# A change to a kernel

A Trainium2 kernel in Tile. Each change is traced through the code before it is run; then its result is given, and at the end why.

## The inputs

From the reference program:

~~~python
kernel_name = 'mk_cond_resid_d4_seqx_r4_e2dbf8'
~~~

The reference program's inputs, by name, type and shape:

~~~text
x: float32 [64, 64, 512]
itok_B_1_198: int32 [64]
itok_Bx257_0_4111: int32 [64, 257]
itok_B_37_3939: int32 [64]
itok_B_0_15: int32 [64]
itok_B_0_6: int32 [64]
L0_cond_weights: float32 [200, 64, 64]
L1_cond_Wq: float32 [512, 512]
L1_cond_Wk: float32 [256, 512]
L1_cond_Wv: float32 [256, 512]
L1_cond_Wo: float32 [512, 512]
L1_cond_q_norm_scale: float32 [64]
L1_cond_k_norm_scale: float32 [64]
L1_cond_k_blocks: float32 [4112, 4, 16, 64]
L1_cond_v_blocks: float32 [4112, 4, 16, 64]
L2_cond_W: float32 [16, 512, 512]
L2_cond_b: float32 [16, 512]
L3_cond_W: float32 [512, 512]
L3_cond_A: float32 [8, 16, 512]
L3_cond_Bm: float32 [8, 512, 16]
L3_cond_scalings: float32 [8]
~~~

## The kernel

This version passes the check below.

~~~python
from collections import deque
from contextlib import ExitStack, nullcontext
import numpy as np
import concourse.bass as bass
import concourse.tile as tile
from concourse import mybir
from concourse.masks import make_identity
from concourse._compat import with_exitstack
F32 = mybir.dt.float32
F16 = mybir.dt.float16
I32 = mybir.dt.int32
AF = mybir.ActivationFunctionType
ALU = mybir.AluOpType
AX = mybir.AxisListType
PSUM = bass.MemoryType.PSUM
DRAM = bass.MemoryType.DRAM
NB, T, D = 64, 64, 512
NPAIR = NB // 2
G, HD, BLOCK, NBLK = 4, 64, 16, 257
NKB = 4112
NW = 21
WIN = NW * BLOCK
NT3 = 3
TS = WIN // NT3
MOFF = 270
TWO_PI = 6.283185307179586
PI_LO = 3.1415925
C1 = 6.28125
C2 = float(np.float32(np.frombuffer(np.uint32(np.frombuffer(np.float32(TWO_PI - C1).tobytes(), np.uint32)[0] & 0xFFFFF000).tobytes(), np.float32)[0]))
C3 = float(TWO_PI - C1 - C2)
MAGIC = 12582912.0
WS = 64.0
def bc(ap, n, axis):
    a = ap.unsqueeze(axis)
    shape = list(a.shape)
    shape[axis] = n
    return a.to_broadcast(shape)
@with_exitstack
def body(ctx, tc, x, kvc, wq, wkv, wo, w3, at, bt, w2, b2, l0w, btwin, irow, icol, frow, fcol,
         c_lat, c_mask, out):
    nc = tc.nc
    V, S, P, PE = nc.vector, nc.scalar, nc.gpsimd, nc.tensor
    def pool(name, bufs, **kw):
        return ctx.enter_context(tc.tile_pool(name=name, bufs=bufs, **kw))
    const = pool("const", 1)
    dram = pool("dram", 1, space=DRAM)
    ps = {n: pool("ps_" + n, k, space=PSUM) for n, k in (("m", 3), ("q", 1), ("s", 1), ("p", 2), ("o", 1))}
    kvp = pool("kvp", 3)
    nr = pool("nr", 2)
    a2 = pool("a2", 2)
    vbuf = [const.tile([TS, 2, NT3, G, HD + 1], F16, name=f"v{j}") for j in range(3)]
    for t in vbuf:
        P.memset(t[:, 0, :, :, HD:], 1.0)
        P.memset(t[:, 1, :, :, HD:], 0.0)
    x1d = dram.tile([NPAIR * 128, 1024], F16, name="x1d")
    kvnew = dram.tile([NB * T, D], F32, name="kvnew")
    wblb = dram.tile([128, 3], F32, name="wblb")
    blkb = dram.tile([NB, NW], F32, name="blkb")
    ident = const.tile([128, 128], F32, name="ident")
    make_identity(nc, ident)
    cosT = const.tile([128, NPAIR, 32], F32, name="cosT")
    sinT = const.tile([128, NPAIR, 32], F32, name="sinT")
    base_i = const.tile([TS, NT3, NB], I32, name="base_i")
    over_i = const.tile([TS, NB, NT3], I32, name="over_i")
    moff = const.tile([1, NB], I32, name="moff")
    sel = const.tile([128, NB], F32, name="sel")
    biasT = const.tile([128, 4, NB], F32, name="biasT")
    ints = const.tile([128, 4, NB], I32, name="ints")
    cond, eids, kvl, aid = (ints[:, i, :] for i in range(4))
    qs_b = const.tile([128, 3, 32], F32, name="qs_b")
    ks_b = const.tile([128, 3, 32], F32, name="ks_b")
    w_q = const.tile([128, 2, 4, 512], F16, name="w_q")
    w_o = const.tile([128, 2, 4, 512], F16, name="w_o")
    w_3 = const.tile([128, 2, 4, 512], F16, name="w_3")
    a_t = const.tile([128, 2, 4, 128], F16, name="a_t")
    b_t = const.tile([128, 2, 512], F16, name="b_t")
    def split(dst_h, dst_l, src):
        S.copy(dst_h, src)
        V.tensor_tensor(dst_l, src, dst_h, ALU.subtract)
    def mm3(pst, lhs, rhs, n, start=True, stop=True):
        seq = [(c, a, b) for c in range(n) for a, b in ((0, 0), (0, 1), (1, 0))]
        for i, (c, a, b) in enumerate(seq):
            PE.matmul(pst, lhsT=lhs(a, c), rhs=rhs(b, c), start=start and i == 0,
                      stop=stop and i == len(seq) - 1)
    def rope_tabs(sc, pr, pl):
        ta = pl.tile([128, 2, 32], F32, name="ta", tag="ta")
        tb = pl.tile([128, 2, 32], F32, name="tb", tag="tb")
        P.tensor_tensor(tb[:, 0, :], sinT[:, pr], sc[:, 2, :], ALU.mult)
        P.tensor_tensor(tb[:, 1, :], sinT[:, pr], sc[:, 0, :], ALU.mult)
        P.tensor_tensor(ta, bc(cosT[:, pr], 2, 1), sc[:, 0:2, :], ALU.mult)
        return ta, tb
    def norm_rope(dst, src, nh, tabs, pl):
        d3 = dst.rearrange("p (h d) -> p h d", h=nh)
        s4 = src.rearrange("p (h a d) -> p h a d", h=nh, a=2)
        d4 = dst.rearrange("p (h a d) -> p h a d", h=nh, a=2)
        ta, tb = tabs
        sq = pl.tile([128, nh, 64], F32, name="sq", tag="sq")
        S.activation(sq.rearrange("p h d -> p (h d)"), src, AF.Square)
        rot = pl.tile([128, nh, 2, 32], F32, name="rot", tag="rot")
        P.tensor_tensor(rot, s4[:, :, ::-1, :], bc(tb, nh, 1), ALU.mult)
        st = pl.tile([128, 3, nh], F32, name="st", tag="st")
        ss, ri, t2 = st[:, 0], st[:, 1], st[:, 2]
        yield
        V.tensor_reduce(ss, sq, AX.X, ALU.add)
        V.tensor_scalar(ss, ss, 64.0e-6, None, ALU.add)
        S.activation(ri, ss, AF.Ln)
        S.activation(ri, ri, AF.Exp, scale=-0.5)
        yield
        V.tensor_tensor(d4, s4, bc(ta, nh, 1), ALU.mult)
        V.scalar_tensor_tensor(t2, ri, -0.5, ri, ALU.mult, ALU.mult)
        yield
        V.tensor_tensor(t2, t2, ss, ALU.mult)
        V.tensor_tensor(d4, d4, rot, ALU.add)
        yield
        V.scalar_tensor_tensor(ri, t2, 1.5, ri, ALU.add, ALU.mult)
        yield
        V.tensor_tensor(d3, d3, bc(ri, 64, 2), ALU.mult)
    dyn, kvs = [], {}
    def dyn_load(t, src, idx, hi):
        with (tc.issue_after(dyn[-1].ins) if dyn else nullcontext()):
            v = nc.sync.value_load(idx, min_val=0, max_val=hi)
        dyn.append(nc.sync.dma_start(out=t, in_=src(v)))
    def load_base(b):
        kv = kvs[b] = kvp.tile([TS, NT3, 512], F32, name="kv", tag="kv")
        for t in range(NT3):
            P.indirect_dma_start(out=kv[:, t, :], out_offset=None, in_=kvc,
                                 in_offset=bass.IndirectOffsetOnAxis(ap=base_i[:, t, b:b + 1], axis=0))
    def load_over(b):
        for t in range(NT3):
            P.indirect_dma_start(out=kvs[b][:, t, :], out_offset=None, in_=kvnew,
                                 in_offset=bass.IndirectOffsetOnAxis(ap=over_i[:, b, t:t + 1], axis=0),
                                 bounds_check=NB * T - 1, oob_is_err=False)
    with tc.tile_pool(name="wkv", bufs=1) as wkvp, tc.tile_pool(name="p1", bufs=3) as p1, \
            tc.tile_pool(name="pro", bufs=1) as pro, tc.tile_pool(name="prw", bufs=1) as prw, \
            tc.tile_pool(name="stg", bufs=1) as stg:
        w_kv = wkvp.tile([128, 2, 4, 512], F16, name="w_kv")
        def iota(t, pattern, base, cm):
            P.iota(t, pattern=pattern, base=base, channel_multiplier=cm, allow_small_or_imprecise_dtypes=True)
        def weight(dst, src, nm, diag=False):
            for c in range(0, 4, 2):
                n = src.shape[-1]
                t = stg.tile([128, 2, n], F32, name=nm, tag="wstage")
                nc.sync.dma_start(out=t, in_=src[:, c:c + 2, :])
                yield
                if diag:
                    for k in range(2):
                        sl = t[:, k, (c + k) * 128:(c + k + 1) * 128]
                        P.tensor_tensor(sl, sl, ident, ALU.add)
                S.activation(dst[:, 0, c:c + 2], t, AF.Copy, scale=WS)
                V.scalar_tensor_tensor(dst[:, 1, c:c + 2], t, WS, dst[:, 0, c:c + 2], ALU.mult, ALU.subtract)
                yield
        gens, kvns, xts, x1s, w0s = {}, {}, {}, {}, {}
        wz = [pro.tile([128, 128], F32, name=f"wz{j}") for j in range(3)]
        for t in wz:
            P.memset(t, 0.0)
        tcol = pro.tile([128, 1], F32, name="tcol")
        for j in range(2):
            iota(tcol[j * 64:(j + 1) * 64, :], [[0, 1]], 0, 1)
        hpi = pro.tile([128, 1], F32, name="hpi")
        P.memset(hpi, TWO_PI / 4)
        def ph_load(pr):
            xt = xts[pr] = p1.tile([128, D], F32, name="xt", tag="xt", bufs=5)
            nc.sync.dma_start(out=xt, in_=x[pr * 128:(pr + 1) * 128, :])
            w0 = w0s[pr] = p1.tile([128, 64], F32, name="w0", tag="w0", bufs=5)
            P.indirect_dma_start(out=w0, out_offset=None, in_=l0w,
                                 in_offset=bass.IndirectOffsetOnAxis(ap=l0i[:, pr:pr + 1], axis=0))
        nc.sync.dma_start(out=ints.rearrange("p i b -> p (i b)"), in_=irow.to_broadcast([128, 4 * NB]))
        frt = pro.tile([128, 160], F32, name="frt")
        nc.scalar.dma_start(out=frt, in_=frow.to_broadcast([128, 160]))
        def by_half(dst, src, op, operand):
            for j in range(2):
                sl = slice(j * 64, (j + 1) * 64)
                op(dst[sl, :], src[sl, :].rearrange("p (a two) -> p a two", two=2)[:, :, j], operand[sl, :])
        l0f = pro.tile([128, NPAIR], F32, name="l0f")
        by_half(l0f, cond, lambda d, i, t: V.tensor_scalar(d, i, 64.0, t, ALU.mult, ALU.add), tcol)
        l0i = pro.tile([128, NPAIR], I32, name="l0i")
        V.tensor_copy(l0i, l0f)
        ph_load(0)
        wk = weight(w_kv, wkv.rearrange("(c p) n -> p c n", p=128), "t_kv")
        next(wk)
        ph_load(1)
        fc = pro.tile([128, 53], F32, name="fc")
        nc.scalar.dma_start(out=fc, in_=fcol)
        ict = pro.tile([128, 4], I32, name="ict")
        nc.scalar.dma_start(out=ict, in_=icol)
        posf = pro.tile([128, NPAIR], F32, name="posf")
        by_half(posf, kvl, lambda d, i, t: V.tensor_scalar(d, i, t, None, ALU.add), tcol)
        ang = prw.tile([128, NPAIR, 32], F32, name="ang", tag="z")
        V.tensor_tensor(ang, bc(posf, 32, 2), bc(frt[:, 128:160], NPAIR, 1), ALU.mult)
        trn = prw.tile([128, NPAIR, 32], F32, name="trn", tag="gm")
        V.tensor_scalar(trn, ang, 1.0 / TWO_PI, MAGIC, ALU.mult, ALU.add)
        V.tensor_scalar(trn, trn, MAGIC, None, ALU.subtract)
        for cst in (C1, C2, C3):
            V.scalar_tensor_tensor(ang, trn, -cst, ang, ALU.mult, ALU.add)
        V.tensor_scalar(ang, ang, PI_LO, -PI_LO, ALU.min, ALU.max)
        S.activation(sinT, ang, AF.Sin)
        S.activation(trn, ang, AF.Abs)
        sin2 = S.activation(cosT, trn, AF.Sin, scale=-1.0, bias=hpi)
        with tc.issue_after(sin2.ins):
            S.preload_act_table_set("natural_log_exp_and_others")
        for i, t in enumerate((qs_b, ks_b)):
            V.tensor_scalar(t[:, 0:2, :].rearrange("p a d -> p (a d)"), frt[:, i * 64:(i + 1) * 64], 1.0, 8.0,
                            ALU.add, ALU.mult)
            V.tensor_scalar(t[:, 2, :], t[:, 1, :], -1.0, None, ALU.mult)
        def side():
            def window(src_i, n, nm):
                sbi = pro.tile([128, n], I32, name="sbi" + nm)
                pf = pro.tile([128, n], F32, name="pf" + nm)
                V.tensor_copy(pf, src_i)
                V.tensor_scalar(sbi, pf, -255.0, 0.0, ALU.add, ALU.max)
                V.tensor_scalar(sbi, sbi, 4, None, ALU.arith_shift_right)
                sbf = pro.tile([128, n], F32, name="sbf" + nm)
                V.tensor_copy(sbf, sbi)
                return pf, sbf
            pfb, sbb = window(kvl, NB, "b")
            delta = pro.tile([1, NB], F32, name="delta")
            V.scalar_tensor_tensor(delta, sbb[0:1, :], -16.0, pfb[0:1, :], ALU.mult, ALU.add)
            V.tensor_scalar(moff, delta, -1.0, float(MOFF), ALU.mult, ALU.add)
            yield
            kv2_i = ict[:, 2:3]
            b257, i2c, bcol, cw = fc[:, 0:1], fc[:, 1:2], fc[:, 2:3], fc[:, 3:51]
            pf2, sb2 = window(kv2_i, 1, "p")
            gi = pro.tile([128, 2], I32, name="gi")
            V.tensor_tensor(gi[:, 0:1], sb2, b257, ALU.add)
            slot_i = pro.tile([128, 1], I32, name="slot_i")
            V.tensor_scalar(slot_i, kv2_i, 4, None, ALU.arith_shift_right)
            slot_f = pro.tile([128, 1], F32, name="slot_f")
            V.tensor_copy(slot_f, slot_i)
            rof = pro.tile([128, 1], F32, name="rof")
            V.scalar_tensor_tensor(rof, slot_f, -16.0, pf2, ALU.mult, ALU.add)
            V.tensor_tensor(slot_f, slot_f, i2c, ALU.add)
            V.tensor_tensor(gi[:, 1:2], slot_f, b257, ALU.add)
            blk_i = pro.tile([NB, NW], I32, name="blk_i")
            wrb_i = pro.tile([128, NW], I32, name="wrb_i")
            P.indirect_dma_start(out=blk_i, out_offset=None, in_=btwin,
                                 in_offset=bass.IndirectOffsetOnAxis(ap=gi[0:NB, 0:1], axis=0))
            P.indirect_dma_start(out=wrb_i, out_offset=None, in_=btwin,
                                 in_offset=bass.IndirectOffsetOnAxis(ap=gi[:, 1:2], axis=0))
            yield
            yield
            blkf = pro.tile([NB, NW], F32, name="blkf")
            V.tensor_copy(blkf, blk_i)
            rowid = pro.tile([NB, NW, BLOCK], F32, name="rowid")
            offr = pro.tile([NB, BLOCK], F32, name="offr")
            iota(offr, [[1, BLOCK]], 0, 0)
            V.scalar_tensor_tensor(rowid, bc(blkf, BLOCK, 2), 16.0, bc(offr, NW, 1), ALU.mult, ALU.add)
            bps = ps["o"].tile([TS, NT3, NB], F32, name="bps", tag="o")
            for t in range(NT3):
                PE.transpose(bps[:, t, :], rowid[:, t * 7:(t + 1) * 7, :].rearrange("b j o -> b (j o)"),
                             ident[:NB, :NB])
            V.tensor_copy(base_i, bps)
            yield
            wbl = pro.tile([128, 3], F32, name="wbl")
            V.tensor_copy(wbl, wrb_i[:, 0:5:2])
            nc.scalar.dma_start(out=wblb, in_=wbl)
            nc.scalar.dma_start(out=blkb, in_=blkf)
            code = pro.tile([128, 3, BLOCK], F32, name="code")
            codef = code.rearrange("p i o -> p (i o)")
            tloc = pro.tile([128, 48], F32, name="tloc")
            V.tensor_scalar(tloc, cw, rof, None, ALU.subtract)
            ok = pro.tile([128, 3, BLOCK], F32, name="ok")
            okf = ok.rearrange("p i o -> p (i o)")
            V.tensor_scalar(okf, tloc, 0.0, None, ALU.is_ge)
            V.scalar_tensor_tensor(okf, tloc, 63.0, okf, ALU.is_le, ALU.mult)
            V.scalar_tensor_tensor(codef, tloc, bcol, okf, ALU.add, ALU.mult)
            yield
            wrow = pro.tile([128, 384], F32, name="wrow")
            nc.scalar.dma_start(out=wrow, in_=wblb.rearrange("a b -> (a b)").unsqueeze(0).to_broadcast([128, 384]))
            blkr = pro.tile([128, NB * NT3, 7], F32, name="blkr")
            nc.scalar.dma_start(out=blkr.rearrange("p a b -> p (a b)"),
                                in_=blkb.rearrange("a b -> (a b)").unsqueeze(0).to_broadcast([128, NB * NW]))
            over = pro.tile([128, 3, 128, 3], F32, name="over")
            nc.scalar.dma_start(out=over, in_=c_lat)
            yield
            for it in range(3):
                ov = over[:, it].rearrange("p a b -> p (a b)")
                V.scalar_tensor_tensor(ov, wrow, wbl[:, it:it + 1], ov, ALU.is_equal, ALU.mult)
                yield
            cps = ps["o"].tile([128, 3, BLOCK], F32, name="cps", tag="o")
            for it in range(3):
                for k in range(3):
                    PE.matmul(cps[:, it, :], lhsT=over[:, k, :, it], rhs=ok[:, k, :], start=(k == 0), stop=(k == 2))
            V.scalar_tensor_tensor(codef, cps.rearrange("p i o -> p (i o)"), 0.0, codef, ALU.is_equal, ALU.mult)
            yield
            vps = ps["o"].tile([TS, NB * NT3], F32, name="vps", tag="o")
            for it in range(3):
                z = prw.tile([128, 8, 128], F32, name="z", tag="z")
                P.memset(z, 0.0)
                V.tensor_copy(z[:, 0:7, 0:BLOCK], bc(code[:, it, :], 7, 1))
                gm = prw.tile([128, NB * NT3, 7], F32, name="gm", tag="gm")
                V.tensor_scalar(gm, blkr, wbl[:, it:it + 1], None, ALU.is_equal)
                zf = z.rearrange("p a b -> p (a b)")
                for j in range(7):
                    PE.matmul(vps, lhsT=zf[:, j * TS:(j + 1) * TS], rhs=gm[:, :, j],
                              start=(it == 0 and j == 0), stop=(it == 2 and j == 6))
                yield
            none = pro.tile([TS, NB * NT3], F32, name="none")
            V.tensor_scalar(none, vps, 0.0, 1.0e6, ALU.is_equal, ALU.mult)
            V.scalar_tensor_tensor(over_i.rearrange("p a b -> p (a b)"), vps, -1.0, none, ALU.add, ALU.add)
            yield
            bg = pro.tile([NB, D], F32, name="bg")
            P.indirect_dma_start(out=bg, out_offset=None, in_=b2,
                                 in_offset=bass.IndirectOffsetOnAxis(ap=ict[0:NB, 1:2], axis=0))
            adf = pro.tile([128, NB], F32, name="adf")
            V.tensor_copy(adf, aid)
            V.tensor_scalar(fc[:, 52:53], fc[:, 52:53], 1.0 / WS, None, ALU.mult)
            V.tensor_scalar(sel, adf, fc[:, 51:52], fc[:, 52:53], ALU.is_equal, ALU.mult)
            yield
            bgp = ps["o"].tile([128, 4, NB], F32, name="bgp", tag="o")
            for c in range(4):
                PE.transpose(bgp[:, c, :], bg[:, c * 128:(c + 1) * 128], ident[:NB, :NB])
            yield
            V.tensor_copy(biasT, bgp)
            yield from weight(w_q, wq.rearrange("(c p) n -> p c n", p=128), "t_q")
            for b in range(3):
                load_base(b)
                yield
            yield from weight(w_o, wo.rearrange("(c p) n -> p c n", p=128), "t_o")
            yield from weight(w_3, w3.rearrange("(c p) n -> p c n", p=128), "t_3", diag=True)
            yield from weight(a_t, at.rearrange("(c p) n -> p c n", p=128), "t_a")
            yield from weight(b_t.rearrange("p h (c n) -> p h c n", c=4), bt.rearrange("p (c n) -> p c n", c=4), "t_b")
        sd = side()
        def ph_wb(pr):
            for j in range(2):
                sl = slice(j * 64, (j + 1) * 64)
                P.tensor_tensor(wz[pr % 3][sl, sl], w0s[pr][sl, :], ident[sl, sl], ALU.add)
            w0s.pop(pr)
        def ph_x(pr):
            xt, wb = xts.pop(pr), wz[pr % 3]
            xps = ps["s"].tile([128, 4, 128], F32, name="xps", tag="s")
            for c in range(4):
                PE.matmul(xps[:, c, :], lhsT=xt[:, c * 128:(c + 1) * 128], rhs=wb, start=True, stop=True)
            x1 = x1s[pr] = p1.tile([128, 2, 4, 128], F16, name="x1", tag="x1")
            split(x1[:, 0], x1[:, 1], xps)
            nc.sync.dma_start(out=x1d[pr * 128:(pr + 1) * 128, :], in_=x1.rearrange("p h c t -> p (h c t)"))
        def ph_kv(pr):
            kps = ps["m"].tile([128, 512], F32, name="kps", tag="m")
            x1 = x1s.pop(pr)
            mm3(kps, lambda h, c: x1[:, h, c, :], lambda h, c: w_kv[:, h, c, :], 4)
            raw = p1.tile([128, 256], F32, name="raw", tag="raw")
            S.activation(raw, kps[:, 0:256], AF.Copy, scale=1.0 / WS)
            kvn = kvns[pr] = p1.tile([128, 512], F32, name="kvn", tag="kvn", bufs=4)
            S.activation(kvn[:, 256:512], kps[:, 256:512], AF.Copy, scale=1.0 / WS)
            gens[pr] = norm_rope(kvn[:, 0:256], raw, 4, rope_tabs(ks_b, pr, p1), p1)
            next(gens[pr])
        def ph_out(pr):
            for _ in gens.pop(pr):
                pass
            nc.sync.dma_start(out=kvnew[pr * 128:(pr + 1) * 128, :], in_=kvns.pop(pr))
        next(wk)
        ph_load(2)
        next(wk)
        ph_wb(0)
        ph_load(3)
        ph_x(0)
        next(wk)
        ph_wb(1)
        for i in range(0, NPAIR + 2):
            if i + 4 < NPAIR:
                ph_load(i + 4)
            if i + 1 < NPAIR:
                ph_x(i + 1)
            if i + 2 < NPAIR:
                ph_wb(i + 2)
            if i < NPAIR:
                ph_kv(i)
            if 0 <= i - 1 < NPAIR:
                next(gens[i - 1])
            next(sd, None)
            if 0 <= i - 2 < NPAIR:
                ph_out(i - 2)
            next(sd, None)
        for _ in sd:
            pass
    w2p = pool("w2p", 4)
    a3 = pool("a3", 2)
    def load_w2(b):
        w = w2s[b] = w2p.tile([128, 4, 512], F32, name="w2t", tag="w2t")
        dyn_load(w, lambda v: w2[bass.ds(v, 1)].rearrange("e p c n -> p (e c) n"), eids[0:1, b:b + 1], 15)
    def load_mask(b):
        m = masks[b] = a2.tile([128, WIN], F32, name="madd", tag="madd")
        dyn_load(m, lambda v: c_mask[:, bass.ds(v, WIN)], moff[0:1, b:b + 1], MOFF)
    def load_x1(pr):
        xs[pr] = a2.tile([128, 2, 4, 128], F16, name="xs", tag="xs", bufs=4)
        nc.sync.dma_start(out=xs[pr].rearrange("p h c t -> p (h c t)"), in_=x1d[pr * 128:(pr + 1) * 128, :])
    pend = deque()
    def flush(n):
        for _ in range(n):
            pend.popleft()()
    def split_later(dst_h, dst_l, src):
        S.copy(dst_h, src)
        pend.append(lambda: V.tensor_tensor(dst_l, src, dst_h, ALU.subtract))
    def q_steps(pr):
        qT = qTs[pr] = a2.tile([128, 2, 2, 2, 2, 64], F16, name="qT", tag="qT", bufs=3)
        x1 = xs[pr]
        tabs = rope_tabs(qs_b, pr, nr)
        qps = ps["q"].tile([128, 512], F32, name="qps", tag="q")
        for c in range(4):
            mm3(qps, lambda h, _: x1[:, h, c, :], lambda h, _: w_q[:, h, c, :], 1, start=c == 0, stop=c == 3)
            if c < 3:
                yield
        qs = nr.tile([128, 512], F32, name="qs", tag="qs", bufs=1)
        S.activation(qs, qps, AF.Copy, scale=1.0 / WS)
        yield
        qr = nr.tile([128, 512], F32, name="qr", tag="qr", bufs=1)
        for _ in norm_rope(qr, qs, 8, tabs, nr):
            yield
        yield
        tps = ps["q"].tile([128, 2, 2, 2, 64], F32, name="tps", tag="q")
        for c in range(4):
            PE.transpose(tps[:, c // 2, :, c % 2, :], qr[:, c * 128:(c + 1) * 128], ident)
        split_later(qT[:, 0], qT[:, 1], tps)
        yield
    def k_part(b, gp):
        kv = kvs[b]
        if gp == 0:
            kTs[b] = a2.tile([128, 2, 2, WIN], F16, name="kT", tag="kT", bufs=3)
        kT = kTs[b]
        kps = ps["m"].tile([128, WIN], F32, name="kTp", tag="m")
        for t in range(NT3):
            PE.transpose(kps[:, t * TS:(t + 1) * TS], kv[:, t, gp * 128:(gp + 1) * 128], ident[:TS, :TS])
        split_later(kT[:, 0, gp], kT[:, 1, gp], kps)
    def v_part(b):
        v = vs[b] = vbuf[b % 3]
        kv5 = kvs[b][:, :, 256:512].rearrange("p t (g d) -> p t g d", g=G)
        S.copy(v[:, 0, :, :, 0:HD], kv5)
        P.tensor_tensor(v[:, 1, :, :, 0:HD], kv5, v[:, 0, :, :, 0:HD], ALU.subtract)
    def o_steps(b):
        pr, b2i = divmod(b, 2)
        on = ons.pop(b)
        if b2i == 0:
            oTs[pr] = a3.tile([128, 2, 4, 128], F16, name="oT", tag="oT")
        oT = oTs[pr]
        otp = ps["m"].tile([128, 2, 128], F32, name="otp", tag="m")
        for gp in range(2):
            PE.transpose(otp[:, gp, :], on[:, 2 * gp:2 * gp + 2, :].rearrange("p g d -> p (g d)"), ident)
        sl = slice(b2i * 64, (b2i + 1) * 64)
        split_later(oT[:, 0, :, sl], oT[:, 1, :, sl], otp.rearrange("p a (h t) -> p (a h) t", h=2))
    def tail_steps(pr):
        x1 = xs.pop(pr)
        x2T = a3.tile([128, 4, 128], F32, name="x2T", tag="x2T")
        x2p = a3.tile([128, 4, 128], F32, name="x2p", tag="x2p")
        P.tensor_tensor(x2p, x1[:, 0], x1[:, 1], ALU.add)
        yield
        oT = oTs.pop(pr)
        wps = ps["m"].tile([128, 4, 128], F32, name="wops", tag="m")
        for oc in range(4):
            mm3(wps[:, oc, :], lambda h, c: w_o[:, h, c, oc * 128:(oc + 1) * 128], lambda h, c: oT[:, h, c, :], 4)
            if oc == 3:
                V.scalar_tensor_tensor(x2T, wps, 1.0 / WS, x2p, ALU.mult, ALU.add)
                P.tensor_tensor(x2p.rearrange("p c (b t) -> p c b t", b=2),
                                x2T.rearrange("p c (b t) -> p c b t", b=2),
                                bc(biasT[:, :, 2 * pr:2 * pr + 2], 64, 3), ALU.add)
            yield
        w2t = (w2s.pop(2 * pr), w2s.pop(2 * pr + 1))
        lps = ps["m"].tile([128, 512], F32, name="l2ps", tag="m")
        for c in range(4):
            for b2i in range(2):
                ts = slice(b2i * 64, (b2i + 1) * 64)
                PE.matmul(lps[ts, :], lhsT=x2T[:, c, ts], rhs=w2t[b2i][:, c, :], start=(c == 0), stop=(c == 3))
            if c < 3:
                yield
        x3n = a3.tile([128, 512], F32, name="x3n", tag="x3n", bufs=1)
        S.copy(x3n, lps)
        yield
        tps = ps["m"].tile([128, 4, 128], F32, name="x3ps", tag="m")
        for c in range(4):
            PE.transpose(tps[:, c, :], x3n[:, c * 128:(c + 1) * 128], ident)
        x3f = x2T
        V.tensor_tensor(x3f, tps, x2p, ALU.add)
        x3 = a3.tile([128, 2, 4, 128], F16, name="x3", tag="x3", bufs=1)
        split_later(x3[:, 0], x3[:, 1], x3f)
        yield
        xps = ps["m"].tile([128, 2, 64], F32, name="xaps", tag="m")
        mm3(xps.rearrange("p a b -> p (a b)"), lambda h, c: a_t[:, h, c, :], lambda h, c: x3[:, h, c, :], 4)
        xaf = a3.tile([128, 2, 64], F32, name="xaf", tag="xaf", bufs=1)
        V.tensor_tensor(xaf, xps, bc(sel[:, 2 * pr:2 * pr + 2], 64, 2), ALU.mult)
        xa = a3.tile([128, 2, 128], F16, name="xa", tag="xa", bufs=1)
        split_later(xa[:, 0], xa[:, 1], xaf.rearrange("p a b -> p (a b)"))
        yield
        yps = ps["m"].tile([128, 512], F32, name="yps", tag="m")
        for c in range(4):
            mm3(yps, lambda h, _: x3[:, h, c, :], lambda h, _: w_3[:, h, c, :], 1, start=c == 0, stop=False)
            yield
        mm3(yps, lambda h, c: xa[:, h, :], lambda h, c: b_t[:, h, :], 1, start=False)
        y = a3.tile([128, 512], F32, name="y", tag="y", bufs=1)
        S.activation(y, yps, AF.Copy, scale=1.0 / WS)
        nc.sync.dma_start(out=out[pr * 128:(pr + 1) * 128, :], in_=y)
        yield
    qTs, oTs, w2s, masks, kTs, sms, mxs, pTs, opss, vs, xs, ons, tails = ({} for _ in range(13))
    def st_scores(u):
        b, g = divmod(u, 4)
        gp, g2 = divmod(g, 2)
        rs = slice(g2 * 64, (g2 + 1) * 64)
        qT = qTs[b // 2]
        sps = ps["s"].tile([128, WIN], F32, name="sps", tag="s")
        for i, (a, k) in enumerate(((0, 0), (0, 1), (1, 0))):
            PE.matmul(sps, lhsT=qT[rs, a, gp, b % 2].rearrange("p h t -> p (h t)"), rhs=kTs[b][rs, k, gp, :],
                      start=(i == 0), stop=(i == 2))
        sm = sms[u] = a2.tile([128, WIN], F32, name="sm", tag="sm", bufs=LEAD)
        mx = mxs[u] = a2.tile([128, 1], F32, name="mx", tag="mx", bufs=6)
        V.tensor_tensor_reduce(out=sm, in0=sps, in1=masks[b], scale=-1.0 / 16, scalar=3.0e38, op0=ALU.add,
                               op1=ALU.min, accum_out=mx)
    def st_exp(u):
        S.activation(sms[u], sms[u], AF.Exp, bias=mxs.pop(u), scale=-1.0)
    def st_pt(u):
        sm = sms.pop(u)
        pps = ps["p"].tile([TS, NT3, 128], F32, name="pps", tag="p")
        for t in range(NT3):
            PE.transpose(pps[:, t, :], sm[:, t * TS:(t + 1) * TS], ident)
        pT = pTs[u] = a2.tile([TS, 2, NT3, 128], F16, name="pT", tag="pT", bufs=3)
        split_later(pT[:, 0], pT[:, 1], pps)
    def st_av(u):
        b, g = divmod(u, 4)
        if g == 0:
            opss[b] = ps["o"].tile([128, G, HD + 1], F32, name="ops", tag="o")
        ops, pT, v = opss[b], pTs.pop(u), vs[b]
        mm3(ops[:, g, :], lambda h, t: pT[:, h, t, :], lambda h, t: v[:, h, t, g, :], NT3)
        if g == 3:
            ops = opss.pop(b)
            rs = a2.tile([128, G, 1], F32, name="rs", tag="rs")
            V.reciprocal(rs, ops[:, :, HD:])
            on = ons[b] = a3.tile([128, G, HD], F32, name="on", tag="on")
            V.tensor_tensor(on, ops[:, :, 0:HD], rs.to_broadcast([128, G, HD]), ALU.mult)
    SLOTS = ("u", "oq", "u", "kt", "t", "t", "kt", "q", "q", "t", "tv", "t",
             "t", "q", "o", "kt", "sq", "q", "kq", "tq", "tq", "tq", "tvq", "")
    qgen = {}
    def slot(i):
        pr, j = divmod(i, 24)
        n = len(pend)
        for c in SLOTS[j]:
            if c == "o":
                b = 2 * pr - 1 + (j >= 12)
                if 0 <= b < NB:
                    o_steps(b)
            elif c in "stu":
                p = pr - "stu".index(c)
                if 0 <= p < NPAIR:
                    if p not in tails:
                        tails[p] = tail_steps(p)
                    next(tails[p], None)
            elif c == "q":
                p = pr + 2 if j > 1 else pr + 1
                if 2 <= p < NPAIR:
                    if p not in qgen:
                        qgen[p] = q_steps(p)
                    next(qgen[p], None)
            elif c in "kv":
                b = 2 * pr + 1 + (j >= 12) + KB
                if KB + 1 <= b < NB:
                    k_part(b, int(j % 12 == 6)) if c == "k" else v_part(b)
        flush(n)
    LEAD = 4
    KB = 1
    NU = NB * 4
    load_x1(0)
    load_x1(1)
    for b in range(2):
        load_over(b)
    for b in range(2):
        load_mask(b)
    for pr in range(2):
        for _ in q_steps(pr):
            flush(len(pend))
    for b in range(KB + 1):
        for gp in range(2):
            k_part(b, gp)
            flush(len(pend))
        v_part(b)
    ctx.enter_context(tc.manual_schedule(engines={e.engine for e in (V, P)}))
    for u in range(-LEAD, NU + 9):
        s = u + LEAD
        b, g = divmod(s, 4)
        if s < NU:
            if g == 0:
                if b % 2 == 0 and b // 2 + 2 < NPAIR:
                    load_x1(b // 2 + 2)
                if b + 2 < NB:
                    if b:
                        load_base(b + 2)
                    load_over(b + 2)
                    load_mask(b + 2)
                load_w2(b)
            n = len(pend)
            st_scores(s)
            flush(n)
        if 0 <= u + LEAD - 1 < NU:
            st_exp(u + LEAD - 1)
        slot(3 * u)
        n = len(pend)
        if 0 <= u + 1 < NU:
            st_pt(u + 1)
        flush(n)
        slot(3 * u + 1)
        if 0 <= u < NU:
            st_av(u)
        slot(3 * u + 2)
    flush(len(pend))
def _layout(i):
    f = lambda n: np.asarray(i[n])
    c = np.ascontiguousarray
    perm = np.array([((2 * gp + g2) * 2 + hh) * 64 + d for gp in range(2) for hh in range(2)
                     for g2 in range(2) for d in range(64)])
    ints = np.stack([f(n) for n in ("itok_B_1_198", "itok_B_0_15", "itok_B_37_3939", "itok_B_0_6")]).astype(np.int32)
    tab = f("itok_Bx257_0_4111").astype(np.int32)
    tabp = np.concatenate([tab, np.repeat(tab[:, -1:], NW, 1)], 1)
    win = np.lib.stride_tricks.sliding_window_view(tabp, NW, axis=1)[:, :NBLK]
    kv = np.concatenate([f("L1_cond_k_blocks").transpose(0, 2, 1, 3), f("L1_cond_v_blocks").transpose(0, 2, 1, 3)],
                        axis=2)
    p = np.arange(128)
    cbw = np.zeros((128, 51), np.float32)
    cbw[:, 0] = (p % 64) * NBLK
    cbw[:, 1] = p // 64
    cbw[:, 2] = (p % 64) * 64 + 1
    j = np.arange(48)[None]
    cbw[:, 3:] = 16 * (j // 16 * 2 + p[:, None] // 64) + j % 16
    order = (p[:, None] % 64 * 8 + np.arange(3)[None] * 2 + p[:, None] // 64).reshape(-1)
    later = (order.reshape(128, 3, 1) > order).astype(np.float32).reshape(128, 3, 128, 3)
    inv = (np.float32(1.0) / np.power(np.float32(10000.0), np.arange(32, dtype=np.float32) / np.float32(32))).astype(np.float32)
    d = np.arange(MOFF + WIN)[None] - MOFF - (p % 64)[:, None]
    mask = np.where((d <= 0) & (d > -256), 0.0, -1.0e30).astype(np.float32)
    return {
        "x": f("x").reshape(NB * T, D),
        "kvc": kv.reshape(NKB * BLOCK, 512),
        "wq": f("L1_cond_Wq")[perm].T,
        "wkv": np.concatenate([f("L1_cond_Wk"), f("L1_cond_Wv")], 0).T,
        "wo": f("L1_cond_Wo")[:, perm].T,
        "w3": f("L3_cond_W").T,
        "at": f("L3_cond_A").reshape(128, 512).T,
        "bt": f("L3_cond_Bm").transpose(0, 2, 1).reshape(128, 512),
        "w2": f("L2_cond_W").reshape(16, 4, 128, 512).transpose(0, 2, 1, 3),
        "b2": f("L2_cond_b"),
        "l0w": f("L0_cond_weights").reshape(200 * 64, 64),
        "btwin": win.reshape(NB * NBLK, NW),
        "irow": ints.reshape(1, 4 * NB),
        "icol": np.tile(ints.T, (2, 1)),
        "frow": np.concatenate([f("L1_cond_q_norm_scale"), f("L1_cond_k_norm_scale"), inv]).reshape(1, 160),
        "fcol": np.concatenate([cbw, (p // 16).astype(np.float32).reshape(128, 1),
                                np.repeat(f("L3_cond_scalings"), 16).reshape(128, 1)], 1),
        "c_lat": later,
        "c_mask": mask,
    }
def kernel(**inputs):
    import concourse.bacc as _bacc
    import concourse.tile as _tile
    from concourse.bass_utils import run_bass_kernel_spmd as _run
    nc = _bacc.Bacc("TRN2", target_bir_lowering=False, num_devices=1)
    arrays, args = {}, []
    for name, a in _layout(inputs).items():
        a = np.ascontiguousarray(a)
        arrays[f"in_{name}_dram"] = a
        args.append(nc.dram_tensor(f"in_{name}_dram", a.shape, mybir.dt.from_np(a.dtype), kind="ExternalInput").ap())
    out = nc.dram_tensor("out_0_dram", (NB * T, D), F32, kind="ExternalOutput").ap()
    with _tile.TileContext(nc) as tc:
        body(tc, *args, out)
    r = _run(nc, [arrays], core_ids=[0])
    return r.results[0]["out_0_dram"].reshape(NB, T, D)
~~~

## The check

Each version is built for the chip and then run in the instruction-level simulator with its race detector on. The run must end, and the outputs must be finite and agree with the reference within bounds. A version can fail by a data race, a semaphore race, a deadlock, NaN or inf, wrong values, a read of memory that it has not written, or a refusal by the build. The simulator fills memory that was never written with NaN and refuses most reads of bytes that still belong to an earlier tile. Tile gives a tile its slot at its first write; tiles of one tag take their slots in the order in which the code first writes them, while other ready work may be reordered; a deadlock over slots is found when the kernel is built.

## Change 1, to the kernel above

~~~diff
--- before.py
+++ after.py
@@ -30,6 +30,7 @@
 C3 = float(TWO_PI - C1 - C2)
 MAGIC = 12582912.0
 WS = 64.0
+EPS = 64.0e-6
 def bc(ap, n, axis):
     a = ap.unsqueeze(axis)
     shape = list(a.shape)
@@ -52,6 +53,8 @@
     for t in vbuf:
         P.memset(t[:, 0, :, :, HD:], 1.0)
         P.memset(t[:, 1, :, :, HD:], 0.0)
+    eps = const.tile([128, 1], F32, name="eps")
+    P.memset(eps, EPS)
     x1d = dram.tile([NPAIR * 128, 1024], F16, name="x1d")
     kvnew = dram.tile([NB * T, D], F32, name="kvnew")
     wblb = dram.tile([128, 3], F32, name="wblb")
@@ -89,27 +92,31 @@
         P.tensor_tensor(tb[:, 1, :], sinT[:, pr], sc[:, 0, :], ALU.mult)
         P.tensor_tensor(ta, bc(cosT[:, pr], 2, 1), sc[:, 0:2, :], ALU.mult)
         return ta, tb
-    def norm_rope(dst, src, nh, tabs, pl):
+    def norm_rope(dst, src, nh, tabs, pl, rot_on, acc):
         d3 = dst.rearrange("p (h d) -> p h d", h=nh)
         s4 = src.rearrange("p (h a d) -> p h a d", h=nh, a=2)
         d4 = dst.rearrange("p (h a d) -> p h a d", h=nh, a=2)
         ta, tb = tabs
         sq = pl.tile([128, nh, 64], F32, name="sq", tag="sq")
-        S.activation(sq.rearrange("p h d -> p (h d)"), src, AF.Square)
         rot = pl.tile([128, nh, 2, 32], F32, name="rot", tag="rot")
-        P.tensor_tensor(rot, s4[:, :, ::-1, :], bc(tb, nh, 1), ALU.mult)
         st = pl.tile([128, 3, nh], F32, name="st", tag="st")
         ss, ri, t2 = st[:, 0], st[:, 1], st[:, 2]
-        yield
-        V.tensor_reduce(ss, sq, AX.X, ALU.add)
-        V.tensor_scalar(ss, ss, 64.0e-6, None, ALU.add)
-        S.activation(ri, ss, AF.Ln)
+        if acc:
+            for h in range(nh):
+                S.activation(sq[:, h, :], src[:, h * 64:(h + 1) * 64], AF.Square, accum_out=ss[:, h:h + 1])
+        else:
+            S.activation(sq.rearrange("p h d -> p (h d)"), src, AF.Square)
+        rot_on.tensor_tensor(rot, s4[:, :, ::-1, :], bc(tb, nh, 1), ALU.mult)
+        yield
+        if not acc:
+            V.tensor_reduce(ss, sq, AX.X, ALU.add)
+        S.activation(ri, ss, AF.Ln, bias=eps)
         S.activation(ri, ri, AF.Exp, scale=-0.5)
         yield
         V.tensor_tensor(d4, s4, bc(ta, nh, 1), ALU.mult)
         V.scalar_tensor_tensor(t2, ri, -0.5, ri, ALU.mult, ALU.mult)
         yield
-        V.tensor_tensor(t2, t2, ss, ALU.mult)
+        V.scalar_tensor_tensor(t2, ss, EPS, t2, ALU.add, ALU.mult)
         V.tensor_tensor(d4, d4, rot, ALU.add)
         yield
         V.scalar_tensor_tensor(ri, t2, 1.5, ri, ALU.add, ALU.mult)
@@ -130,6 +137,8 @@
             P.indirect_dma_start(out=kvs[b][:, t, :], out_offset=None, in_=kvnew,
                                  in_offset=bass.IndirectOffsetOnAxis(ap=over_i[:, b, t:t + 1], axis=0),
                                  bounds_check=NB * T - 1, oob_is_err=False)
+    man = ExitStack()
+    man.enter_context(tc.manual_schedule(engines={e.engine for e in (V, S, P)}))
     with tc.tile_pool(name="wkv", bufs=1) as wkvp, tc.tile_pool(name="p1", bufs=3) as p1, \
             tc.tile_pool(name="pro", bufs=1) as pro, tc.tile_pool(name="prw", bufs=1) as prw, \
             tc.tile_pool(name="stg", bufs=1) as stg:
@@ -149,7 +158,7 @@
                 S.activation(dst[:, 0, c:c + 2], t, AF.Copy, scale=WS)
                 V.scalar_tensor_tensor(dst[:, 1, c:c + 2], t, WS, dst[:, 0, c:c + 2], ALU.mult, ALU.subtract)
                 yield
-        gens, kvns, xts, x1s, w0s = {}, {}, {}, {}, {}
+        gens, kvns, xts, x1s, w0s, tabs = {}, {}, {}, {}, {}, {}
         wz = [pro.tile([128, 128], F32, name=f"wz{j}") for j in range(3)]
         for t in wz:
             P.memset(t, 0.0)
@@ -159,8 +168,9 @@
         hpi = pro.tile([128, 1], F32, name="hpi")
         P.memset(hpi, TWO_PI / 4)
         def ph_load(pr):
-            xt = xts[pr] = p1.tile([128, D], F32, name="xt", tag="xt", bufs=5)
+            xt = xts[pr] = p1.tile([128, D], F32, name="xt", tag="xt", bufs=4)
             nc.sync.dma_start(out=xt, in_=x[pr * 128:(pr + 1) * 128, :])
+        def ph_w0(pr):
             w0 = w0s[pr] = p1.tile([128, 64], F32, name="w0", tag="w0", bufs=5)
             P.indirect_dma_start(out=w0, out_offset=None, in_=l0w,
                                  in_offset=bass.IndirectOffsetOnAxis(ap=l0i[:, pr:pr + 1], axis=0))
@@ -175,6 +185,8 @@
         by_half(l0f, cond, lambda d, i, t: V.tensor_scalar(d, i, 64.0, t, ALU.mult, ALU.add), tcol)
         l0i = pro.tile([128, NPAIR], I32, name="l0i")
         V.tensor_copy(l0i, l0f)
+        for pr in range(4):
+            ph_w0(pr)
         ph_load(0)
         wk = weight(w_kv, wkv.rearrange("(c p) n -> p c n", p=128), "t_kv")
         next(wk)
@@ -321,10 +333,20 @@
             yield from weight(b_t.rearrange("p h (c n) -> p h c n", c=4), bt.rearrange("p (c n) -> p c n", c=4), "t_b")
         sd = side()
         def ph_wb(pr):
+            w0 = w0s.pop(pr)
+            ta = p1.tile([128, 2, 32], F32, name="ta", tag="ta", bufs=4)
+            tb = p1.tile([128, 2, 32], F32, name="tb", tag="tb")
+            tabs[pr] = ta, tb
+            last = {}
             for j in range(2):
                 sl = slice(j * 64, (j + 1) * 64)
-                P.tensor_tensor(wz[pr % 3][sl, sl], w0s[pr][sl, :], ident[sl, sl], ALU.add)
-            w0s.pop(pr)
+                i = P.tensor_tensor(wz[pr % 3][sl, sl], w0[sl, :], ident[sl, sl], ALU.add)
+                k = P.tensor_tensor(tb[:, j, :], sinT[:, pr], ks_b[:, 2 * (1 - j), :], ALU.mult)
+                if j:
+                    tc.declare_no_dep(i.ins, last["i"].ins, reason="disjoint partitions")
+                    tc.declare_no_dep(k.ins, last["k"].ins, reason="disjoint columns")
+                last = {"i": i, "k": k}
+            P.tensor_tensor(ta, bc(cosT[:, pr], 2, 1), ks_b[:, 0:2, :], ALU.mult)
         def ph_x(pr):
             xt, wb = xts.pop(pr), wz[pr % 3]
             xps = ps["s"].tile([128, 4, 128], F32, name="xps", tag="s")
@@ -341,7 +363,7 @@
             S.activation(raw, kps[:, 0:256], AF.Copy, scale=1.0 / WS)
             kvn = kvns[pr] = p1.tile([128, 512], F32, name="kvn", tag="kvn", bufs=4)
             S.activation(kvn[:, 256:512], kps[:, 256:512], AF.Copy, scale=1.0 / WS)
-            gens[pr] = norm_rope(kvn[:, 0:256], raw, 4, rope_tabs(ks_b, pr, p1), p1)
+            gens[pr] = norm_rope(kvn[:, 0:256], raw, 4, tabs.pop(pr), p1, V, True)
             next(gens[pr])
         def ph_out(pr):
             for _ in gens.pop(pr):
@@ -362,6 +384,8 @@
                 ph_x(i + 1)
             if i + 2 < NPAIR:
                 ph_wb(i + 2)
+            if i + 4 < NPAIR:
+                ph_w0(i + 4)
             if i < NPAIR:
                 ph_kv(i)
             if 0 <= i - 1 < NPAIR:
@@ -372,6 +396,7 @@
             next(sd, None)
         for _ in sd:
             pass
+    man.close()
     w2p = pool("w2p", 4)
     a3 = pool("a3", 2)
     def load_w2(b):
@@ -403,7 +428,7 @@
         S.activation(qs, qps, AF.Copy, scale=1.0 / WS)
         yield
         qr = nr.tile([128, 512], F32, name="qr", tag="qr", bufs=1)
-        for _ in norm_rope(qr, qs, 8, tabs, nr):
+        for _ in norm_rope(qr, qs, 8, tabs, nr, P, False):
             yield
         yield
         tps = ps["q"].tile([128, 2, 2, 2, 64], F32, name="tps", tag="q")
~~~

### Trace

1. The hunks, in order.
- `EPS = 64.0e-6`, a constant.
- New const tile `eps` [128,1] fp32, written by `P.memset(eps, EPS)`.
- `norm_rope` gains `rot_on` and `acc`. With `acc`, the Square runs per head with `accum_out=ss[:, h:h + 1]`. The epsilon moves into the `Ln` bias and into a `scalar_tensor_tensor`. Tags sq, rot, st.
- `tc.manual_schedule` for V, S, P opened before the phase-1 pools.
- New dict `tabs`.
- Tag xt goes from 5 slots to 4. The w0 gather moves into `ph_w0` (tag w0, 5 slots).
- `ph_w0(0..3)` before `ph_load(0)`.
- `ph_wb` now builds the K rope tables: tag ta with `bufs=4`, tag tb with the default of p1, which is 3. Two `declare_no_dep` calls.
- `ph_kv` takes `tabs.pop(pr)`, `rot_on=V`, `acc=True`.
- `ph_w0(i + 4)` after `ph_wb(i + 2)` in the loop.
- `man.close()` after the phase-1 pools.
- `q_steps` passes `P, False`.

2. Arithmetic. Before, `ss` held sum+eps, `ri = exp(-0.5 ln ss)` and `t2 = -0.5 ri² · ss`. Now `ss` holds the bare sum, and `Ln` with `bias=eps` takes ln(sum+eps). `V.scalar_tensor_tensor(t2, ss, EPS, t2, ALU.add, ALU.mult)` gives (sum+eps)·t2, the same value. `eps` is written by the memset at the top, before any `Ln`, and is an fp32 [128,1] SBUF operand. In the `acc` path each head writes its own column of `ss`, h = 0..3, from 64 columns of `raw`. All four are written before `Ln` reads `ss`. Whether the accumulator restarts per instruction is builder behaviour that the printed lines leave out.

3. Table indices. `ks_b[:, 2 * (1 - j), :]` is row 2 for j=0 and row 0 for j=1, matching `rope_tabs`. `ks_b`, `sinT` and `cosT` are written before `ph_wb(0)` in program order. The name `tabs` in `q_steps` is a local, and in `norm_rope` a parameter, so neither collides with the dict.

4. The two `declare_no_dep` calls. The wz writes go to `[0:64, 0:64]` and `[64:128, 64:128]`; the tb writes go to `tb[:, 0]` and `tb[:, 1]`. Both pairs are disjoint in bytes, and neither instruction reads what its partner writes. The later readers, the matmul in `ph_x` and the rot product, are not named in either call.

5. Tag w0, 5 slots. `ph_w0(0..3)` take four; `ph_wb(0)` and `ph_wb(1)` read two of them in the prologue. Trip i reads w0(i+2), then writes w0(i+4). With w0(i+3) that makes three tiles live at most. Last: `ph_w0(31)` at i=27, read at i=29. `l0i` is written by `V.tensor_copy(l0i, l0f)` just above the first gather.

6. Tag xt, 4 slots. Prologue: loads 0, 1, 2, 3 fill all four, and `ph_x(0)` reads xt0. Trip 0: `ph_load(4)` needs xt0's slot, whose reader is already written in the code. Trip i: `ph_load(i+4)` takes the slot of xt(i), read by `ph_x(i)` in trip i-1. Every release precedes the write that needs it.

7. Tag tb, 3 slots. Writer `ph_wb(pr)` on P. The reader is `rot_on.tensor_tensor(rot, ..., bc(tb, nh, 1), ...)`, before the first `yield`, so it runs inside `ph_kv(pr)`. Prologue: tb0, tb1. Trip 0: tb2 takes the third slot, then `ph_kv(0)` reads tb0. Trip 1: `ph_wb(3)` needs tb0's slot, released in trip 0. Trip 15: tb17 takes tb14's slot, read in trip 14. Trip 29: tb31 takes tb28's. Three slots are exactly enough.

8. Tag ta, 4 slots. The reader is `V.tensor_tensor(d4, s4, bc(ta, nh, 1), ALU.mult)`, after the second `yield`. The generator advances as follows: `ph_kv(pr)` in trip pr runs segment 1; `next(gens[i - 1])` in trip pr+1 runs segment 2 (`Ln`, `Exp`); `ph_out(i - 2)` in trip pr+2 runs the rest. So ta(pr) is read at the end of trip pr+2. It is written by `ph_wb(pr)` in trip pr-2.
- Prologue: ta0, ta1. Trip 0: ta2. Trip 1: ta3, and all four slots are held.
- Trip 2: `ph_wb(4)` writes ta4 early in the trip. `ph_out(0)`, the reader of ta0, stands later in the same trip.

Five tiles are live in program order against four slots. The write of ta4 on P has to wait for a V instruction written after it.

9. Is that wait a cycle? V and P are both in the manual schedule, taken here as program order per engine, as the name and its use in phase 2 indicate; the implementation is not printed. The ta4 write is the last P instruction of `ph_wb(4)`; wz[1] and tb4 come before it. The read of ta0 needs every V instruction ahead of it in trip 2:
- `ph_x(3)` split: needs `wz[0]` from `ph_wb(3)`, trip 1.
- `ph_kv(2)` rot: needs tb2, trip 0.
- `next(gens[1])`: S only, since `acc` is true.
- one `next(sd, None)`.

The side step decides it.

10. Counting side steps. Each trip makes two calls; the call before `ph_out` in trip i is number 2i+1. Segment 1 is `window`/`moff`. Segment 2 ends with the two indirect gathers `blk_i` and `wrb_i` on P, in trip 0. Segment 3 is empty. Segment 4 (trip 1) has `iota(offr)` on P and `bps`. Segment 5 (trip 2, first call) is `wbl`, `tloc`, `okf`, `codef` on V. It reads `wrb_i`, `rof` and `cw`, all from earlier, and has no P instruction. In trip 2, V reaches the read of ta0 and P resumes.

11. Later trips. P stalls the same way at ta(i+2) in every trip from 2 to 29. A cycle arises where an odd segment holds a P instruction that a V instruction of that segment needs.
- 6: the `wrow`, `blkr`, `over` DMAs.
- 7, 8, 9: the three `ov` products.
- 10: `cps`.
- 11, 12, 13: the `vps` loop.

Segment 11 is the first call of trip 5. It contains `P.memset(z, 0.0)` and then `V.tensor_copy(z[:, 0:7, 0:BLOCK], ...)`, a write after write on `z` that Tile orders.

Trip 5 on P: the ta7 write in `ph_wb(7)`, the `ph_w0(9)` gather, then `P.memset(z)`. Trip 5 on V: the copy into `z`, then the read of ta3 in `ph_out(3)`. At that point ta3, ta4, ta5 and ta6 hold the four slots, and the readers of ta4 to ta6 are later still on V.

The chain closes: ta7 waits for the release of ta3; that release waits for the V read in `ph_out(3)`; that read is behind the copy into `z`; the copy waits for the memset; the memset is behind ta7 on P. Segment 13 in trip 6 repeats it with ta8 and ta4.

12. raw, rot and st have 3 slots, are written in `ph_kv(i)` and are released by `ph_out(i)` in trip i+2; sq, also with 3 slots, has its last access in `ph_kv(i)`. `ph_kv(i+3)` comes after that, so they fit. kvn has 4. Space: xt loses 2048 bytes per partition, ta gains 256, `eps` is small. Phase 2 changes only in the epsilon handling.

13. Weighing. Values, indices and the declared independences hold. The one fault found is tag ta: five live tiles on four slots, harmless in trips 2 to 4, and a closed cycle in trip 5 through `P.memset(z, 0.0)` once V and P keep program order. It does not depend on timing, and a slot deadlock surfaces at build, before any value is computed. The remaining doubt is whether `manual_schedule` lets the memset pass the stalled ta7 write, or whether the builder objects to a new operand first. The forecast is a deadlock.

Verdict before the run: it deadlocks (chance of passing: 14 in 100).

### Result

The version deadlocked.

~~~text
DeadlockException: Deadlock detected!
Tile t_q_907 (needed by I-908, InstDMACopy from kernel.py::152) is waiting for a slot of tag 'wstage' of pool 'stg' (bufs=1); all of that tag's slots are held by t_q_847.
Tile madd_2370 (needed by I-2380, InstDMACopy from kernel.py::129) is waiting for a slot of tag 'madd' (without tag= or offset=, a tile's tag is its name) of pool 'a2' (bufs=2); all of that tag's slots are held by madd_2219, madd_2230.
Tile xs_3031 (needed by I-3032, InstDMACopy from kernel.py::410) is waiting for a slot of tag 'xs' (without tag= or offset=, a tile's tag is its name) of pool 'a2' (bufs=4); all of that tag's slots are held by xs_2197, xs_2199, xs_2359, xs_2600.
Tile ta_587 (needed by I-593, InstTensorTensor from kernel.py::349) is waiting for a slot of tag 'ta' (without tag= or offset=, a tile's tag is its name) of pool 'p1' (bufs=4); all of that tag's slots are held by ta_328, ta_388, ta_461, ta_519.
Tile xt_797 (needed by I-798, InstDMACopy from kernel.py::172) is waiting for a slot of tag 'xt' (without tag= or offset=, a tile's tag is its name) of pool 'p1' (bufs=4); all of that tag's slots are held by xt_508, xt_576, xt_657, xt_728.
Tile raw_692 (needed by I-693, InstActivation from kernel.py::363) is waiting for a slot of tag 'raw' (without tag= or offset=, a tile's tag is its name) of pool 'p1' (bufs=3); all of that tag's slots are held by raw_485, raw_543, raw_611.
If the tiles on a line above must be live at the same time, raise bufs= for their tag or give some of them another tag.
  line 679, in kernel: with _tile.TileContext(nc) as tc:
~~~

## Trying a fix

Step 11 found this cycle. In the message, ta_587 is its ta7, waiting at line 349 of `ph_wb`, and ta_328, ta_388, ta_461 and ta_519 are ta3 to ta6. A fifth slot gives ta7 room before `ph_out(3)`; the other waits follow.

~~~diff
--- before.py
+++ after.py
@@ -335,5 +335,5 @@
         def ph_wb(pr):
             w0 = w0s.pop(pr)
-            ta = p1.tile([128, 2, 32], F32, name="ta", tag="ta", bufs=4)
+            ta = p1.tile([128, 2, 32], F32, name="ta", tag="ta", bufs=5)
             tb = p1.tile([128, 2, 32], F32, name="tb", tag="tb")
             tabs[pr] = ta, tb
~~~

With five slots, trip i writes ta(i+2) into the slot of ta(i-3), whose last reader stands in `ph_out(i-3)` of trip i-1, so the write waits only for earlier code. The slot adds 256 bytes per partition, against 2048 saved on xt. Tags raw, tb, w0 and xt also wait backwards. What remains open is whether the accumulator output and the two `declare_no_dep` calls behave as the change assumes, since the deadlock hid the run. A pass is likely. Chance of passing: 84 in 100.

The patched version passed the check.

The pass confirms that a fifth `ta` slot cures the fault for the check; the patched version was not run on a chip. The other waits in the message went with it, and the accumulator output and both `declare_no_dep` calls passed together. The patch adds no order and gives up 256 bytes per partition. Writing `ta` in `ph_kv`, as before the change, would by the same count need only three slots; that was not run.

## Why change 1 failed

A tag needs as many slots as it has tiles between first write and last access, read or write, unless the stalled write can wait for an access that nothing behind that write holds up. The rule follows from the closing line of the message and from the program order on each engine listed in the manual schedule. Before the change, `ph_kv(i)` wrote `ta`, so three live tiles met the three slots of `p1`, and the first phase was not manually scheduled.

On a chip. The build stops while the instructions are being ordered, so no program exists and nothing reaches a chip.

The trace in hindsight. Steps 8 and 11 decided it, and both hold. The repeat that step 11 names in trip 6 follows from program order, but the ordering stops in trip 5, so it was not seen. Step 9 rested on the unprinted `manual_schedule`; the deadlock supports its reading as program order. Step 2 left the accumulator restart open; the patched version keeps `accum_out` and passes, which settles it for the simulator only. The doubts of step 13, that the memset might pass the stalled write or that an operand might be refused first, are closed.

To carry over. When a change moves a tile's write to an earlier trip of a software pipeline, or its last read to a later one, recount the tiles of that tag live between write and last read against `bufs`. If the count exceeds it, look for an instruction that is held behind the stalled write and that the releasing read, or something ahead of that read, waits for; under a manual schedule that lists the write's engine, everything later on that engine inside it is held behind it.
